# A change to a kernel

A Trainium2 kernel in Tile. Each change is traced through the code before it is run; then its result is given, and at the end why.

## The inputs

From the reference program:

~~~python
kernel_name = 'mk_gnn_preln_d1_gnn_r8_c1a144'
def setup_inputs(seed: int=0):
    np.random.seed(seed)
    _w = jnp.asarray
    def _rec_inputs():
        import jax
        import jax.numpy as jnp
        _gk = jax.random.key(seed)
        x = -0.0005121 + 1.001 * jax.random.normal(jax.random.fold_in(_gk, 1), (12500, 64), jnp.float32)
        _s = jax.random.randint(jax.random.fold_in(_gk, 2), (200000,), 0, 12500, jnp.int32)
        _d = jax.random.randint(jax.random.fold_in(_gk, 3), (200000,), 0, 12500, jnp.int32)
        _loop = jnp.arange(12500, dtype=jnp.int32)
        src = jnp.concatenate([_s, _d, _loop])
        dst = jnp.concatenate([_d, _s, _loop])
        _o = jnp.argsort(dst, stable=True)
        src = src[_o]
        dst = dst[_o]
        edge_attr_32 = -9.77346e-05 + 0.999888 * jax.random.normal(jax.random.fold_in(_gk, 12), (412500, 32), jnp.float32)
        return (x, src, dst, edge_attr_32)
    x, src, dst, edge_attr_32 = _rec_inputs()
    def _L0_gnn_setup():
        import jax, jax.numpy as jnp
        import numpy as np
        N_NODES = 6250
        N_EDGES = 200000
        NODE_DIM = 64
        EDGE_DIM = 32
        UNITS = 64
        def _glorot(key, shape):
            fan_in, fan_out = (shape[0], shape[1])
            lim = jnp.sqrt(6.0 / (fan_in + fan_out))
            return jax.random.uniform(key, shape, jnp.float32, -lim, lim)
        key = jax.random.key(seed)
        ks = jax.random.split(key, 16)
        msg_in = 2 * NODE_DIM + EDGE_DIM
        upd_in = NODE_DIM + UNITS
        return {'node_features': jax.random.normal(ks[0], (N_NODES, NODE_DIM), jnp.float32), 'edge_features': jax.random.normal(ks[1], (N_EDGES, EDGE_DIM), jnp.float32), 'senders': jax.random.randint(ks[2], (N_EDGES,), 0, N_NODES, jnp.int32), 'receivers': jnp.sort(jax.random.randint(ks[3], (N_EDGES,), 0, N_NODES, jnp.int32)), 'W1': _glorot(ks[4], (msg_in, UNITS)), 'b1': jnp.zeros((UNITS,), jnp.float32), 'W2': _glorot(ks[5], (UNITS, UNITS)), 'b2': jnp.zeros((UNITS,), jnp.float32), 'Wa1': _glorot(ks[6], (msg_in, UNITS)), 'ba1': jnp.zeros((UNITS,), jnp.float32), 'Wa2': _glorot(ks[7], (UNITS, 1)), 'ba2': jnp.zeros((1,), jnp.float32), 'Wu1': _glorot(ks[8], (upd_in, UNITS)), 'bu1': jnp.zeros((UNITS,), jnp.float32), 'Wu2': _glorot(ks[9], (UNITS, UNITS)), 'bu2': jnp.zeros((UNITS,), jnp.float32)}
    _L0_gnn_all = _L0_gnn_setup()
    _L0_gnn_in = {k: v for k, v in _L0_gnn_all.items() if k in ('W1', 'b1', 'W2', 'b2', 'Wa1', 'ba1', 'Wa2', 'ba2', 'Wu1', 'bu1', 'Wu2', 'bu2')}
    del _L0_gnn_all
    return {'x': x, 'src': src, 'dst': dst, 'edge_attr_32': edge_attr_32, 'L0_gnn_W1': _L0_gnn_in['W1'], 'L0_gnn_b1': _L0_gnn_in['b1'], 'L0_gnn_W2': _L0_gnn_in['W2'], 'L0_gnn_b2': _L0_gnn_in['b2'], 'L0_gnn_Wa1': _L0_gnn_in['Wa1'], 'L0_gnn_ba1': _L0_gnn_in['ba1'], 'L0_gnn_Wa2': _L0_gnn_in['Wa2'], 'L0_gnn_ba2': _L0_gnn_in['ba2'], 'L0_gnn_Wu1': _L0_gnn_in['Wu1'], 'L0_gnn_bu1': _L0_gnn_in['bu1'], 'L0_gnn_Wu2': _L0_gnn_in['Wu2'], 'L0_gnn_bu2': _L0_gnn_in['bu2']}
~~~

## The kernel

This version passes the check below. Parts that the changes do not touch are left out, as marked.

~~~python
from contextlib import ExitStack
import concourse.bass as bass
import concourse.tile as tile
from concourse import bass_isa, mybir
from concourse._compat import with_exitstack
from concourse.masks import make_identity
F32 = mybir.dt.float32
I32 = mybir.dt.int32
AF = mybir.ActivationFunctionType
ALU = mybir.AluOpType
AX = mybir.AxisListType
ENG = mybir.EngineType
PSUM = bass.MemoryType.PSUM
DRAM = bass.MemoryType.DRAM
P = 128
D = 64
DE = 32
U = 64
C = 2 * U
S1 = U + 1
K = 8
G = 16
R = 32
SHIFT = 8
W = R + SHIFT
WR = 64
H = K // 2
E2 = H * P
B = 4
NQ = 4
TABLES = 4
EPS = 1e-5
NEG = -3.0e38
BIG = 3.0e38
WHY = "a receiver's number; windows past the last node are padded"
@with_exitstack
def gnn_kernel(ctx: ExitStack, tc: tile.TileContext, n_edges, x, src, dst, dst_row, first, edge,
               W1, b1, W2, b2, Wa1, ba1, Wa2, ba2, Wu1, bu1, Wu2, bu2, out):
    nc = tc.nc
    NB = x.shape[0] // P
    T = src.shape[1]
    NG = T // K
    NP = NB * P
    CB = 14 if NB % 14 == 0 else 1
    full = n_edges // P
    const = ctx.enter_context(tc.tile_pool(name="const", bufs=1))
    dram = ctx.enter_context(tc.tile_pool(name="dram", bufs=1, space=DRAM))
    ts_d = dram.tile([NP, C], F32, name="ts_d")
    tr_d = dram.tile([NP + WR, C], F32, name="tr_d")
    hT_d = dram.tile([D, NB, P], F32, name="hT_d")
    bu_d = dram.tile([U, NB, P], F32, name="bu_d")
    xb_d = dram.tile([NP, D], F32, name="xb_d")
    ident = const.tile([P, P], F32, name="ident")
    make_identity(nc, ident)
    w_node = const.tile([D + 1, 2 * C + U], F32, name="w_node")
    nc.vector.memset(w_node[D:D + 1, C:2 * C], 0.0)
    nc.sync.dma_start(w_node[:D, 0:U], Wa1[0:D, :])
    nc.sync.dma_start(w_node[:D, U:C], W1[0:D, :])
    nc.sync.dma_start(w_node[D:D + 1, 0:U], ba1[None, :])
    nc.sync.dma_start(w_node[D:D + 1, U:C], b1[None, :])
    nc.scalar.dma_start(w_node[:D, C:C + U], Wa1[D:2 * D, :])
    nc.scalar.dma_start(w_node[:D, C + U:2 * C], W1[D:2 * D, :])
    nc.scalar.dma_start(w_node[:D, 2 * C:], Wu1[0:D, :])
    nc.scalar.dma_start(w_node[D:D + 1, 2 * C:], bu1[None, :])
    nc.vector.tensor_scalar(w_node[:, 0:2 * C], w_node[:, 0:2 * C], 0.5, None, op0=ALU.mult)
    we = const.tile([P, C], F32, name="we")
    nc.vector.memset(we, 0.0)
    for r in (0, 64, 96):
        nc.scalar.dma_start(we[r:r + DE, 0:U], Wa1[2 * D:, :])
        nc.scalar.dma_start(we[r:r + DE, U:], W1[2 * D:, :])
    nc.vector.tensor_scalar(we, we, 0.5, None, op0=ALU.mult)
    src_sb = const.tile([P, T], I32, name="src_sb")
    base_sb = const.tile([1, NG + 1], I32, name="base_sb")
    nc.scalar.dma_start(base_sb[:, :NG], first)
    def across(ap, n, name, dtype=F32, parts=P):
        t = const.tile([parts, n], dtype, name=name)
        nc.scalar.dma_start(t, bass.AP(tensor=ap.tensor, offset=ap.offset, ap=[[0, parts], [1, n]]))
        return t
    wa2 = across(Wa2, U, "wa2")
    ba2_c = across(ba2, 1, "ba2_c")
    bu2_r = across(bu2, D, "bu2_r")
    w2b = const.tile([S1, U], F32, name="w2b")
    nc.scalar.dma_start(w2b[:U, :], W2)
    nc.scalar.dma_start(w2b[U:S1, :], b2[None, :])
    wu1a = const.tile([U, U], F32, name="wu1a")
    nc.scalar.dma_start(wu1a, Wu1[D:, :])
    wu2 = const.tile([U, D], F32, name="wu2")
    nc.scalar.dma_start(wu2, Wu2)
    iota_w = const.tile([P, 2, W], F32, name="iota_w")
    nc.gpsimd.iota(iota_w, pattern=[[-SHIFT, 2], [1, W]], base=0, channel_multiplier=0,
                   allow_small_or_imprecise_dtypes=True)
    iota_p = const.tile([P, 1], F32, name="iota_p")
# ... lines 93 to 95 left out
    real = const.tile([P, K], F32, name="real")
# ... lines 97 to 99 left out
    unreal = const.tile([P, K], F32, name="unreal")
    nc.vector.tensor_scalar(unreal, real, 1.0, BIG, op0=ALU.subtract, op1=ALU.mult)
    zero = const.tile([P, P], F32, name="zero")
    nc.vector.memset(zero, 0.0)
    nc.scalar.dma_start(tr_d[NP:, :], zero[:WR, :])
    dloc = const.tile([P, T], F32, name="dloc")
    bj = const.tile([WR, NG, 2], F32, name="bj")
    far = const.tile([P, 3], F32, name="far")
    wrong = const.tile([P, 1], I32, name="wrong")
    gather = ctx.enter_context(tc.tile_pool(name="gather", bufs=8))
    with tc.tile_pool(name="node1", bufs=1) as node1, \
            tc.tile_pool(name="node", bufs=2) as node, \
            tc.tile_pool(name="node_ps", bufs=2, space=PSUM) as node_ps:
        x_v = x.rearrange("(p b) d -> p b d", b=NB)
        xcs = []
        for c in range(0, NB, CB):
            xc = node.tile([P, CB, D], F32, name="xc", bufs=3)
# ... lines 117 to 119 left out
        dst_sb = node1.tile([P, T], I32, name="dst_sb")
        nc.sync.dma_start(dst_sb, dst)
        base_p = node1.tile([P, NG], I32, name="base_p")
        nc.sync.dma_start(base_p, bass.AP(tensor=first.tensor, offset=first.offset,
                                          ap=[[0, P], [1, NG]]))
        hT = node1.tile([D + 1, NB, P], F32, name="hT")
        nc.gpsimd.memset(hT[D:D + 1], 1.0)
        def windows():
            nc.vector.tensor_tensor(dloc.rearrange("p (g k) -> p g k", k=K),
                                    dst_sb.rearrange("p (g k) -> p g k", k=K),
                                    base_p[:, :, None].to_broadcast([P, NG, K]), ALU.subtract)
            last4 = dloc.rearrange("p (g k) -> p g k", k=K)[:, :, H:]
            nc.vector.tensor_scalar(last4, last4, -float(SHIFT), None, op0=ALU.add)
            for h in range(2):
                nc.vector.tensor_scalar(bj[:, :, h], base_p[:WR, :], iota_p[:WR], float(SHIFT * h),
                                        op0=ALU.add, op1=ALU.add)
            fall = node1.tile([P, NG - 1], F32, name="fall")
            nc.vector.tensor_tensor(fall, base_p[:, :NG - 1], base_p[:, 1:], ALU.subtract)
            nc.vector.tensor_reduce(far[:, 2:3], fall, AX.X, ALU.max)
        for c in range(0, NB, CB):
# ... lines 140 to 142 left out
            mean = node.tile([P, CB], F32, name="mean")
            nc.vector.tensor_reduce(mean, xc, AX.X, ALU.add)
            nc.vector.tensor_scalar(mean, mean, 1.0 / D, None, op0=ALU.mult)
            xm = node.tile([P, CB, D], F32, name="xm")
            nc.vector.tensor_tensor(xm, xc, mean[:, :, None].to_broadcast([P, CB, D]), ALU.subtract)
            sq = node.tile([P, CB, D], F32, name="sq")
            nc.scalar.activation(sq, xm, AF.Square)
            rstd = node.tile([P, CB], F32, name="rstd")
# ... lines 151 to 154 left out
            h = node.tile([P, CB, D], F32, name="h")
            nc.vector.scalar_tensor_tensor(h, xm, 0.0, rstd[:, :, None].to_broadcast([P, CB, D]),
                                           op0=ALU.max, op1=ALU.mult)
            ts = node.tile([P, CB, C], F32, name="ts")
            for b in range(0, CB, 4):
                n = min(4, CB - b)
                pt = node_ps.tile([D, 4, P], F32, name="pt")
                for i in range(n):
                    nc.tensor.transpose(pt[:, i, :], h[:, b + i, :], ident)
                nc.vector.tensor_copy(hT[:D, c + b:c + b + n, :], pt[:, :n, :])
                pn = node_ps.tile([P, 4, C], F32, name="pn")
                for i in range(n):
                    nc.tensor.matmul(pn[:, i, :], hT[:, c + b + i, :], w_node[:, 0:C],
                                     start=True, stop=True)
                nc.scalar.copy(ts[:, b:b + n, :], pn[:, :n, :])
            nc.sync.dma_start(ts_d.rearrange("(p b) f -> p b f", b=NB)[:, c:c + CB, :], ts)
            nc.scalar.dma_start(hT_d[:, c:c + CB, :], hT[:D, c:c + CB, :])
        for c in range(0, NB, CB):
            tr = node.tile([P, CB, C], F32, name="tr")
            for b in range(0, CB, 4):
                n = min(4, CB - b)
                pn = node_ps.tile([P, 4, C], F32, name="pn")
                for i in range(n):
                    tc.keep_in_program_order(
                        nc.tensor.matmul(pn[:, i, :], hT[:, c + b + i, :], w_node[:, C:2 * C],
                                         start=True, stop=True))
                nc.vector.tensor_copy(tr[:, b:b + n, :], pn[:, :n, :])
            nc.scalar.dma_start(tr_d[:NP, :].rearrange("(p b) f -> p b f", b=NB)[:, c:c + CB, :], tr)
    one_pass(tc, n_edges, locals())
    again = nc.values_load(wrong[0:1, 0:1], min_val=0, max_val=1,
                           skip_runtime_bounds_check_because="it is the outcome of a comparison")
    with tc.If(again > 0):
        general(tc, n_edges, locals(), dst)
def node_bias(tc, b, v, work, ps):
    nc = tc.nc
    NB, w_node = v["NB"], v["w_node"]
    n = min(4, NB - b)
    hb = work.tile([D + 1, 4, P], F32, name="hb")
    nc.vector.memset(hb[D:, :, :], 1.0)
    nc.sync.dma_start(hb[:D, :n, :], v["hT_d"][:, b:b + n, :])
    pb = ps.tile([P, 4, P], F32, name="mt")
    nc.tensor.matmul(pb[:U, :n, :], w_node[:, 2 * C:], hb[:, :n, :], start=True, stop=True)
    bu = work.tile([U, 4, P], F32, name="bu")
    nc.scalar.copy(bu[:, :n, :], pb[:U, :n, :])
    nc.sync.dma_start(v["bu_d"][:, b:b + n, :], bu[:, :n, :])
def node_rest(tc, b, v, work):
    nc = tc.nc
    NB = v["NB"]
    n = min(4, NB - b)
    xt = work.tile([P, 4, P], F32, name="hb")[:, :n, :D]
    nc.sync.dma_start(xt, v["x"].rearrange("(p b) d -> p b d", b=NB)[:, b:b + n, :])
    nc.vector.tensor_tensor(xt, xt, v["bu2_r"][:, None, :].to_broadcast([P, n, D]), ALU.add)
    nc.sync.dma_start(v["xb_d"].rearrange("(p b) d -> p b d", b=NB)[:, b:b + n, :], xt)
def one_pass(tc, n_edges, v):
    nc = tc.nc
    NB, T, NG, NP, CB = (v[k] for k in ("NB", "T", "NG", "NP", "CB"))
    ident, iota_w, bj, dloc, src_sb, base_sb, real, unreal, far, wrong = (
        v[k] for k in ("ident", "iota_w", "bj", "dloc", "src_sb", "base_sb", "real", "unreal",
                       "far", "wrong"))
    ts_d, tr_d, bu_d, edge, dst_row = (v[k] for k in ("ts_d", "tr_d", "bu_d", "edge", "dst_row"))
    wa2, ba2_c, w2b, wu1a, wu2, we, gather = (
        v[k] for k in ("wa2", "ba2_c", "w2b", "wu1a", "wu2", "we", "gather"))
    ACTS, WINS, AHEAD = 8, 3, 2
    starts = list(range(0, NG - 1, B)) + [NG - 1]
    NS = len(starts)
    batch = [sum(1 for i in starts if i <= g) - 1 for g in range(NG)]
    size = [e - i for i, e in zip(starts, starts[1:] + [NG])]
    pin = tc.keep_in_program_order
    with ExitStack() as ctx:
        keep = ctx.enter_context(tc.tile_pool(name="keep", bufs=1))
        sums = keep.tile([P, NP + W], F32, name="sums")
        nmax = keep.tile([P, NS + 1], F32, name="nmax")
        nc.vector.memset(nmax[:, 0:1], BIG)
        scale = keep.tile([P, NS], F32, name="scale")
        total = keep.tile([P, 1], F32, name="total")
        nc.vector.memset(total, 0.0)
        start = keep.tile([P, 1], F32, name="start")
        nc.vector.memset(start[0:U], 0.0)
        nc.vector.memset(start[U:], BIG)
        wu2h = keep.tile([P, 2, D], F32, name="wu2h")
        nc.vector.memset(wu2h, 0.0)
        for h in range(2):
            nc.scalar.dma_start(wu2h[h * U:(h + 1) * U, h, :], wu2)
        nc.vector.tensor_scalar(wu2h, wu2h, 0.5, None, op0=ALU.mult)
        w2u = keep.tile([S1, U], F32, name="w2u")
        acts = [keep.tile([P, K, S1], F32, name=f"acts{i}") for i in range(ACTS)]
        for a in acts:
            nc.vector.memset(a[:, :, U:S1], 1.0)
        wins = [keep.tile([P, 2, 2, C], F32, name=f"wins{i}") for i in range(WINS)]
        for w in wins:
            nc.vector.memset(w, 0.0)
            for r in range(2):
                rows = slice(WR + r * DE, WR + (r + 1) * DE)
                nc.vector.tensor_copy(w[rows, :, r, :], we[rows, None, :].to_broadcast([DE, 2, C]))
        with tc.tile_pool(name="work2", bufs=2) as work2, \
                tc.tile_pool(name="small", bufs=3) as small, \
                tc.tile_pool(name="pre_ps", bufs=AHEAD + 1, space=PSUM) as pre_ps, \
                tc.tile_pool(name="one_ps", bufs=1, space=PSUM) as one_ps:
            pes, gss, lgs, ps_, psums, sps, pps, ohs, ees, mts = ({} for _ in range(10))
            w2t_ps = one_ps.tile([P, 4, P], F32, name="mt")[:U, 0, :S1]
            nc.tensor.transpose(w2t_ps, w2b, ident[:S1, :S1])
            w2t = small.tile([U, S1], F32, name="w2t", bufs=1)
            nc.vector.tensor_copy(w2t, w2t_ps)
            w2u_ps = one_ps.tile([P, 4, P], F32, name="mt")[:S1, 0, :U]
# ... lines 259 to 261 left out
            tr_w = bass.AP(tensor=tr_d.tensor, offset=tr_d.offset,
                           ap=[[C, NP + WR - SHIFT], [SHIFT * C, 2], [1, C]])
            def registers(g, engine, at):
                n = min(NQ, NG - g)
                _, regs = nc.values_load_multi_w_load_instructions(
                    base_sb[0:1, g:g + n], engines=[engine], min_val=0, max_val=NP - 1,
                    skip_runtime_bounds_check_because=WHY)
                for i in range(n):
                    at[g + i] = regs[i]
            def load(g):
# ... lines 272 to 274 left out
                gs = gss[g] = gather.tile([P, K, C], F32, name="gs")
# ... lines 276 to 279 left out
                if g % NQ == 0:
                    n = min(NQ, NG - g) * E2
                    eo = work2.tile([P, NQ, E2], F32, name="eo")
                    db = work2.tile([WR, NQ, E2], I32, name="db")
                    for i in range(g, min(g + NQ, NG)):
                        ees[i] = eo[:, i - g, :], db[:, i - g, :]
                    nc.sync.dma_start(eo.rearrange("p g e -> p (g e)")[WR:, :n],
                                      edge[:, g * E2:g * E2 + n])
                    for r in range(2):
                        nc.sync.dma_start(
                            db.rearrange("p g e -> p (g e)")[r * R:(r + 1) * R, :n],
                            bass.AP(tensor=dst_row.tensor, offset=dst_row[r:r + 1, g * E2:].offset,
                                    ap=[[0, R], [1, n]]))
                eo, db = ees.pop(g)
                win = wins[g % WINS]
                for r in range(2):
                    nc.sync.dma_start(win[r * R:(r + 1) * R, :, r, :],
                                      tr_w[bass.ds(at_sp[g], R), :, :])
                pin(nc.vector.tensor_tensor(
                    eo[:WR, :].rearrange("p (h e) -> p h e", h=2),
                    db.rearrange("p (h e) -> p h e", h=2),
                    bj[:, g, :, None].to_broadcast([WR, 2, E2 // 2]), ALU.is_equal))
                pe = pes[g] = pre_ps.tile([P, K, C], F32, name="pe")
                for q in range(H):
                    pin(nc.tensor.matmul(pe[:, 2 * q:2 * q + 2, :], eo[:, q * P:(q + 1) * P],
                                         win[:, q // 2, :, :], start=True, stop=True))
            def begin(g):
                pin(nc.vector.tensor_tensor(gss[g], pes[g], gss[g], ALU.add))
                pin(nc.scalar.activation(pes[g], gss[g], AF.Tanh))
            def end(g):
                s = batch[g]
                if g == starts[s]:
                    lgs[s] = small.tile([P, B * K], F32, name="lg")
                gs, th = gss.pop(g), pes.pop(g)
                pin(nc.vector.scalar_tensor_tensor(acts[g % ACTS][:, :, 0:U], th[:, :, U:C], 1.0,
                                                   gs[:, :, U:C], op0=ALU.add, op1=ALU.mult))
                att = work2.tile([P, K, U], F32, name="att")
                pin(nc.vector.scalar_tensor_tensor(att, th[:, :, 0:U], 1.0, gs[:, :, 0:U],
                                                   op0=ALU.add, op1=ALU.mult))
                pin(nc.vector.tensor_tensor(att, att, wa2[:, None, :].to_broadcast([P, K, U]),
                                            ALU.mult))
                k = (g - starts[s]) * K
                pin(nc.vector.tensor_reduce(lgs[s][:, k:k + K], att, AX.X, ALU.add))
                if g == starts[s] + size[s] - 1:
                    mts[s] = top(s)
            def top(s):
                n = size[s] * K
                lg = lgs[s]
                pin(nc.vector.tensor_tensor(lg[:, :n], lg[:, :n], ba2_c.to_broadcast([P, n]), ALU.add))
                if s == NS - 1:
                    pin(nc.vector.tensor_tensor(lg[:, n - K:n], lg[:, n - K:n], real, ALU.mult))
                    pin(nc.vector.tensor_tensor(lg[:, n - K:n], lg[:, n - K:n], unreal, ALU.add))
                mx = small.tile([P, 1], F32, name="mx")
                pin(nc.vector.tensor_reduce(mx, lg[:, :n], AX.X, ALU.max))
                mt = one_ps.tile([P, 4, P], F32, name="mt")[:, 0, :]
                pin(nc.tensor.transpose(mt, mx.to_broadcast([P, P]), ident))
                return mt
            def weigh(s):
                n = size[s] * K
                gm = small.tile([P, 1], F32, name="gm")
                pin(nc.vector.tensor_reduce(gm, mts.pop(s), AX.X, ALU.max, negate=True))
                pin(nc.vector.tensor_tensor(nmax[:, s + 1:s + 2], gm, nmax[:, s:s + 1], ALU.min))
                fall = small.tile([P, 1], F32, name="fall")
                pin(nc.vector.tensor_tensor(fall, nmax[:, s + 1:s + 2], nmax[:, s:s + 1], ALU.subtract))
                pin(nc.scalar.activation(scale[:, s:s + 1], fall, AF.Exp))
                p = ps_[s] = small.tile([P, B * K], F32, name="p")
                psum = small.tile([P, 1], F32, name="psum")
                pin(nc.scalar.activation(p[:, :n], lgs.pop(s)[:, :n], AF.Exp, bias=nmax[:, s + 1:s + 2],
                                         accum_out=psum))
                psums[s] = psum
            def same(g):
                oh = ohs[g] = work2.tile([P, K, W], F32, name="oh")
                pin(nc.vector.tensor_tensor(
                    oh.rearrange("p (h k) w -> p h k w", h=2),
                    dloc[:, g * K:(g + 1) * K].rearrange("p (h k) -> p h k", h=2)[:, :, :, None]
                    .to_broadcast([P, 2, H, W]),
                    iota_w[:, :, None, :].to_broadcast([P, 2, H, W]), ALU.is_equal))
            def by_node(g):
                k = (g - starts[batch[g]]) * K
                wt = work2.tile([P, K, W], F32, name="wt")
                pin(nc.vector.tensor_tensor(
                    wt, ohs.pop(g), ps_[batch[g]][:, k:k + K, None].to_broadcast([P, K, W]), ALU.mult))
                sp = sps[g] = one_ps.tile([S1, W], F32, name="sp")
                for j in range(K):
                    pin(nc.tensor.matmul(sp, acts[g % ACTS][:, j, :], wt[:, j, :],
                                         start=j == 0, stop=j == K - 1))
            def out_of(g):
                sp = sps[g]
                ss = sps[g] = work2.tile([S1, W], F32, name="ss")
                pin(nc.scalar.copy(ss, sp))
            def project(g):
                pp = pps[g] = one_ps.tile([P, 4, P], F32, name="mt")[:U, 0, :W]
                pin(nc.tensor.matmul(pp, w2u, sps.pop(g), start=True, stop=True))
            def put(g):
                if g % NQ == 0:
                    registers(g, ENG.DVE, at_dve)
# ... lines 376 to 378 left out
                if g == starts[s]:
                    pin(nc.vector.scalar_tensor_tensor(here, here, scale[:U, s:s + 1], pp,
                                                       op0=ALU.mult, op1=ALU.add))
                else:
                    pin(nc.vector.tensor_tensor(here, here, pp, ALU.add))
                pin(nc.vector.tensor_copy(sums[U:, bass.ds(at_dve[g], W)],
                                          nmax[U:, s + 1:s + 2].to_broadcast([P - U, W])))
            at, weighed = [None, None], [0]
            def weigh_upto(s):
                while weighed[0] <= s:
                    weigh(weighed[0])
                    weighed[0] += 1
            def sum_up(g):
                one, two = at
                if one is not None:
                    out_of(one)
                yield
                if two is not None:
                    put(two)
                yield
                if one is not None:
                    project(one)
                if g is not None:
                    s = batch[g]
                    weigh_upto(s)
                    same(g)
                    if g == starts[s]:
                        pin(nc.vector.scalar_tensor_tensor(total, total, scale[:, s:s + 1],
                                                           psums.pop(s), op0=ALU.mult, op1=ALU.add))
                    by_node(g)
                at[:] = g, one
                yield
            for g in range(AHEAD):
                load(g)
            done = 0
            for g in range(NG):
                more = None
                if done <= g - B - 1 and g < NG - 1 or g == NG - 2 and done < starts[batch[g]]:
                    more, done = sum_up(done), done + 1
                begin(g)
                if more:
                    next(more)
                if g < 4:
                    w = -(-(NP + W) // 4)
                    piece = sums[:, g * w:min((g + 1) * w, NP + W)]
                    pin(nc.scalar.activation(piece, start.to_broadcast([P, piece.shape[1]]), AF.Copy))
                if more:
                    next(more)
                if g + AHEAD < NG:
                    load(g + AHEAD)
                if more:
                    next(more)
                end(g)
                if batch[g] and g == starts[batch[g]]:
                    weigh_upto(batch[g] - 1)
                if g >= NG - 3:
                    upto = starts[batch[g]] - 1 if g == NG - 3 else g + 1
                    for i in list(range(done, upto)) + [None, None] * (g > NG - 3):
                        for _ in sum_up(i):
                            pass
                    done = max(done, upto)
                if g == min(30, NG):
                    pin(nc.vector.tensor_reduce(far[:, 0:1], dloc, AX.X, ALU.max))
                    pin(nc.vector.tensor_scalar(far[:, 0:1], far[:, 0:1], -float(R - 1), None,
                                                op0=ALU.add))
                if g == min(40, NG):
                    pin(nc.vector.tensor_reduce(far[:, 1:2], dloc, AX.X, ALU.min, negate=True))
                if g >= 16 and g // 4 - 4 < -(-NB // 4):
                    if g % 4 == 2:
                        node_bias(tc, (g // 4 - 4) * 4, v, work2, one_ps)
                    elif g % 4 == 0:
                        node_rest(tc, (g // 4 - 4) * 4, v, work2)
        with tc.tile_pool(name="upd1", bufs=1) as upd1, \
                tc.tile_pool(name="upd", bufs=3) as work, \
                tc.tile_pool(name="upd_ps", bufs=3, space=PSUM) as upd_ps:
            xb_v = v["xb_d"].rearrange("(p b) d -> p b d", b=NB)
            out_v = v["out"].rearrange("(p b) d -> p b d", b=NB)
            sv = sums[:, :NP].rearrange("f (p b) -> f b p", b=NB)
            last = nmax[:, NS:NS + 1]
            ones = upd1.tile([P, P], F32, name="ones")
            nc.vector.memset(ones, 1.0)
            all_ps = upd_ps.tile([P, P], F32, name="worst_ps", bufs=1)
            nc.tensor.matmul(all_ps[:, 0:1], ones, total, start=True, stop=True)
            inv = upd1.tile([P, 1], F32, name="inv")
            nc.vector.reciprocal(inv, all_ps[:, 0:1])
            assert NB % 2 == 0
            for c in range(0, NB, 2 * H):
                n = min(H, (NB - c) // 2)
                bu = work.tile([P, H, P], F32, name="bu_in")
                for h in range(2):
                    nc.sync.dma_start(bu[h * U:(h + 1) * U, :n, :], bu_d[:, c + h * n:c + (h + 1) * n, :])
                xb = work.tile([P, 2 * H, D], F32, name="xb")
                nc.sync.dma_start(xb[:, :2 * n, :], xb_v[:, c:c + 2 * n, :])
                fac = work.tile([U, 2 * H, P], F32, name="fac", bufs=2)
                nc.scalar.activation(fac[:, :2 * n, :], sv[U:, c:c + 2 * n, :], AF.Exp, bias=last[U:],
                                     scale=-1.0)
                uT = work.tile([P, H, P], F32, name="uT")
                for h in range(2):
                    cols = slice(h * n, (h + 1) * n)
                    nc.vector.scalar_tensor_tensor(
                        uT[h * U:(h + 1) * U, :n, :], sv[:U, c + h * n:c + (h + 1) * n, :], inv[:U],
                        fac[:, cols, :], op0=ALU.mult, op1=ALU.mult)
                nc.vector.tensor_tensor(uT[:, :n, :], uT[:, :n, :], bu[:, :n, :], ALU.add)
                th = work.tile([P, H, P], F32, name="th", bufs=2)
                nc.scalar.activation(th[:, :n, :], uT[:, :n, :], AF.Tanh, scale=0.5)
                nc.vector.scalar_tensor_tensor(uT[:, :n, :], th[:, :n, :], 1.0, uT[:, :n, :],
                                               op0=ALU.add, op1=ALU.mult)
                po = upd_ps.tile([P, H, 2, D], F32, name="po")
                for i in range(n):
                    nc.tensor.matmul(po[:, i, :, :], uT[:, i, :], wu2h, start=True, stop=True)
                res = work.tile([P, 2 * H, D], F32, name="res")
                nc.vector.tensor_tensor(res[:, :2 * n, :].rearrange("p (h i) d -> p i h d", h=2),
                                        po[:, :n, :, :],
                                        xb[:, :2 * n, :].rearrange("p (h i) d -> p i h d", h=2), ALU.add)
                nc.sync.dma_start(out_v[:, c:c + 2 * n, :], res[:, :2 * n, :])
            worst = upd1.tile([P, 1], F32, name="worst")
            nc.vector.tensor_reduce(worst, far, AX.X, ALU.max)
            worst_ps = upd_ps.tile([P, P], F32, name="worst_ps", bufs=1)
            nc.tensor.transpose(worst_ps, worst.to_broadcast([P, P]), ident)
            nc.vector.tensor_reduce(worst, worst_ps, AX.X, ALU.max)
            two = [work.tile([P, 2 * H, D], F32, name="res") for _ in range(3)]
            for t in two:
                nc.vector.tensor_scalar(t[:, 0, 0:1], worst, 0.0, None, op0=ALU.is_gt)
            nc.vector.tensor_tensor(two[0][:, 0, 0:1], two[0][:, 0, 0:1], two[1][:, 0, 0:1], ALU.max)
            nc.vector.tensor_tensor(wrong, two[0][:, 0, 0:1], two[2][:, 0, 0:1], ALU.max)
def general(tc, n_edges, v, dst):
    nc = tc.nc
    NB, T, NG, NP, CB, full = (v[k] for k in ("NB", "T", "NG", "NP", "CB", "full"))
    ident, src_sb, ts_d, tr_d, edge, dram = (
        v[k] for k in ("ident", "src_sb", "ts_d", "tr_d", "edge", "dram"))
    wa2, ba2_c, bu2_r, w2b, wu1a, wu2, bu_d, w_edge = (
        v[k] for k in ("wa2", "ba2_c", "bu2_r", "w2b", "wu1a", "wu2", "bu_d", "we"))
    with ExitStack() as ctx:
        keep = ctx.enter_context(tc.tile_pool(name="keep_g", bufs=1))
        act_d = dram.tile([P, T, S1], F32, name="act_d")
        sum_d = [dram.tile([NP + P, S1], F32, name=f"sum_d{r}") for r in range(TABLES)]
        before = keep.tile([P, P], F32, name="before")
        nc.vector.memset(before, 1.0)
        nc.gpsimd.affine_select(before, before, pattern=[[-1, P]], compare_op=ALU.is_gt, fill=0.0,
                                base=0, channel_multiplier=1)
        spare = keep.tile([P, 1], F32, name="spare")
        nc.gpsimd.iota(spare, pattern=[[0, 1]], base=NP, channel_multiplier=1,
                       allow_small_or_imprecise_dtypes=True)
        dst_sb = keep.tile([P, T], I32, name="dst_g")
        nc.sync.dma_start(dst_sb, dst)
        dstf = keep.tile([P, T], F32, name="dstf")
        nc.vector.tensor_copy(dstf, dst_sb)
        logit = keep.tile([P, T], F32, name="logit")
        zero = keep.tile([P, 9 * S1], F32, name="zero_g")
        nc.vector.memset(zero, 0.0)
        rows = (NP + P) // P
        for r in range(TABLES):
            flat = sum_d[r].rearrange("(p b) f -> p (b f)", p=P)
            for b in range(0, rows, 9):
                n = min(9, rows - b) * S1
                nc.scalar.dma_start(flat[:, b * S1:b * S1 + n], zero[:, :n])
        with tc.tile_pool(name="bu_g", bufs=2) as work, \
                tc.tile_pool(name="bu_g_ps", bufs=2, space=PSUM) as bu_ps:
            for b in range(0, NB, 4):
                node_bias(tc, b, v, work, bu_ps)
        with tc.tile_pool(name="gather_g", bufs=2) as gather, \
                tc.tile_pool(name="edge_g", bufs=2) as work, \
                tc.tile_pool(name="edge_g_ps", bufs=2, space=PSUM) as edge_ps:
            for g in range(0, T, G):
                ng = min(G, T - g)
                et = work.tile([DE, 2, G // 2 * P], F32, name="et")
# ... lines 545 to 547 left out
                act = work.tile([P, G, S1], F32, name="act")
                nc.vector.memset(act[:, :, U:S1], 1.0)
                for k in range(0, ng, K):
                    gs = gather.tile([P, K, C], F32, name="gs_g")
                    gd = gather.tile([P, K, C], F32, name="gd_g")
# ... lines 553 to 558 left out
                    pe = edge_ps.tile([P, K, C], F32, name="pe_g")
# ... lines 560 to 566 left out
                    att = work.tile([P, K, U], F32, name="att_g")
# ... lines 568 to 576 left out
        top = keep.tile([P, 1], F32, name="top")
        nc.vector.tensor_reduce(top, logit, AX.X, ALU.max)
        top_all = keep.tile([P, 1], F32, name="top_all")
        nc.gpsimd.partition_all_reduce(top_all, top, P, bass_isa.ReduceOp.max)
        nc.vector.tensor_scalar(top_all, top_all, -1.0, None, op0=ALU.mult)
        nc.scalar.activation(logit, logit, AF.Exp, bias=top_all)
        total = keep.tile([P, 1], F32, name="total_g")
        nc.vector.tensor_reduce(total, logit, AX.X, ALU.add)
        inv = keep.tile([P, 1], F32, name="inv_g")
        nc.gpsimd.partition_all_reduce(inv, total, P, bass_isa.ReduceOp.add)
        nc.vector.reciprocal(inv, inv)
        with tc.tile_pool(name="sums_g", bufs=2) as work, \
                tc.tile_pool(name="sums_g_ps", bufs=2, space=PSUM) as sums_ps:
            for g in range(0, T, G):
                ng = min(G, T - g)
                act = work.tile([P, G, S1], F32, name="act")
                nc.sync.dma_start(act[:, :ng, :], act_d[:, g:g + ng, :])
                for k in range(0, ng, K):
                    t = g + k
                    mine = dstf[:, t:t + K]
                    row = sums_ps.tile([P, K, P], F32, name="row")
                    for j in range(K):
                        nc.tensor.transpose(row[:, j, :], dstf[:, t + j:t + j + 1].to_broadcast([P, P]), ident)
                    same = work.tile([P, K, P], F32, name="same")
                    nc.vector.tensor_tensor(same, row, mine[:, :, None].to_broadcast([P, K, P]), ALU.is_equal)
                    weight = work.tile([P, K, P], F32, name="weight")
# ... lines 603 to 605 left out
                    later = work.tile([P, K], F32, name="later")
                    nc.vector.tensor_reduce(later, same, AX.X, ALU.max)
                    away = work.tile([P, K], F32, name="away")
                    nc.vector.tensor_scalar(away, mine, -1.0, spare, op0=ALU.mult, op1=ALU.add)
                    nc.vector.tensor_tensor(away, away, later, ALU.mult)
                    to = work.tile([P, K], I32, name="to")
                    nc.vector.tensor_tensor(to, away, mine, ALU.add)
                    ps = sums_ps.tile([P, K, P], F32, name="ps_g")
# ... lines 614 to 616 left out
                    sm = work.tile([P, K, S1], F32, name="sm")
# ... lines 618 to 626 left out
        with tc.tile_pool(name="upd_g", bufs=2) as work, \
                tc.tile_pool(name="upd_g_ps", bufs=2, space=PSUM) as upd_ps:
            for c in range(0, NB, CB):
                part = work.tile([P, TABLES, CB, S1], F32, name="part")
# ... lines 631 to 634 left out
                xc = work.tile([P, CB, D], F32, name="xc_g")
                nc.sync.dma_start(xc, x_v[:, c:c + CB, :])
                res = work.tile([P, CB, D], F32, name="res_g")
                for b in range(0, CB, 4):
                    n = min(4, CB - b)
                    pa = upd_ps.tile([S1, 4, P], F32, name="pa")
                    for i in range(n):
                        nc.tensor.transpose(pa[:, i, :], part[:, 0, b + i, :], ident)
                    sT = work.tile([S1, 4, P], F32, name="sT")
                    nc.vector.tensor_copy(sT[:, :n, :], pa[:, :n, :])
                    pg = upd_ps.tile([U, 4, P], F32, name="pg")
                    nc.tensor.matmul(pg[:, :n, :], w2b, sT[:, :n, :], start=True, stop=True)
                    aT = work.tile([U, 4, P], F32, name="aT")
                    nc.vector.tensor_scalar(aT[:, :n, :], pg[:, :n, :], inv[:U], None, op0=ALU.mult)
                    pu = upd_ps.tile([U, 4, P], F32, name="pu_g")
                    nc.tensor.matmul(pu[:, :n, :], wu1a, aT[:, :n, :], start=True, stop=True)
                    uT = work.tile([U, 4, P], F32, name="uT_g")
                    bb = work.tile([U, 4, P], F32, name="bb_g")
# ... lines 653 to 655 left out
                    po = upd_ps.tile([P, 4, D], F32, name="po_g")
# ... lines 657 to 662 left out
_WEIGHTS = ["W1", "b1", "W2", "b2", "Wa1", "ba1", "Wa2", "ba2", "Wu1", "bu1", "Wu2", "bu2"]
def kernel(x, src, dst, edge_attr_32, **weights):
# ... lines 665 to 667 left out
    x, src, dst, edge = (np.asarray(a) for a in (x, src, dst, edge_attr_32))
    n, e = x.shape[0], src.shape[0]
    nb = -(-n // P)
    t = -(-e // (P * K)) * K
    def padded(a, rows, mode="constant"):
        return np.pad(a, [(0, rows - a.shape[0])] + [(0, 0)] * (a.ndim - 1), mode=mode)
    dst_row = padded(dst, t * P, "edge")
# ... lines 675 to 687 left out
    args = [nc.dram_tensor(k, v.shape, mybir.dt.from_np(v.dtype), kind="ExternalInput").ap()
            for k, v in arrays.items()]
    out = nc.dram_tensor("out_0_dram", (nb * P, D), F32, kind="ExternalOutput").ap()
# ... lines 691 to 695 left out
~~~

## The check

Each version is built for the chip and then run in the instruction-level simulator with its race detector on. The run must end, and the outputs must be finite and agree with the reference within bounds. A version can fail by a data race, a semaphore race, a deadlock, NaN or inf, wrong values, a read of memory that it has not written, or a refusal by the build. The simulator fills memory that was never written with NaN and refuses most reads of bytes that still belong to an earlier tile. Tile gives a tile its slot at its first write; tiles of one tag take their slots in the order in which the code first writes them, while other ready work may be reordered; a deadlock over slots is found when the kernel is built.

## Change 1, to the kernel above

~~~diff
--- before.py
+++ after.py
@@ -49,6 +49,7 @@
     tr_d = dram.tile([NP + WR, C], F32, name="tr_d")
     hT_d = dram.tile([D, NB, P], F32, name="hT_d")
     bu_d = dram.tile([U, NB, P], F32, name="bu_d")
+    bq_d = dram.tile([U, NP], F32, name="bq_d")
     xb_d = dram.tile([NP, D], F32, name="xb_d")
     ident = const.tile([P, P], F32, name="ident")
     make_identity(nc, ident)
@@ -185,7 +186,7 @@
                            skip_runtime_bounds_check_because="it is the outcome of a comparison")
     with tc.If(again > 0):
         general(tc, n_edges, locals(), dst)
-def node_bias(tc, b, v, work, ps):
+def node_bias(tc, b, v, work, ps, quads=False):
     nc = tc.nc
     NB, w_node = v["NB"], v["w_node"]
     n = min(4, NB - b)
@@ -195,8 +196,12 @@
     pb = ps.tile([P, 4, P], F32, name="mt")
     nc.tensor.matmul(pb[:U, :n, :], w_node[:, 2 * C:], hb[:, :n, :], start=True, stop=True)
     bu = work.tile([U, 4, P], F32, name="bu")
-    nc.scalar.copy(bu[:, :n, :], pb[:U, :n, :])
-    nc.sync.dma_start(v["bu_d"][:, b:b + n, :], bu[:, :n, :])
+    if quads and n == 4:
+        nc.scalar.copy(bu.rearrange("u b p -> u (b p)").rearrange("u (p b) -> u b p", b=4), pb[:U])
+    else:
+        nc.scalar.copy(bu[:, :n, :], pb[:U, :n, :])
+    to = v["bq_d"].rearrange("u (b p) -> u b p", p=P) if quads else v["bu_d"]
+    nc.sync.dma_start(to[:, b:b + n, :], bu[:, :n, :])
 def node_rest(tc, b, v, work):
     nc = tc.nc
     NB = v["NB"]
@@ -211,11 +216,11 @@
     ident, iota_w, bj, dloc, src_sb, base_sb, real, unreal, far, wrong = (
         v[k] for k in ("ident", "iota_w", "bj", "dloc", "src_sb", "base_sb", "real", "unreal",
                        "far", "wrong"))
-    ts_d, tr_d, bu_d, edge, dst_row = (v[k] for k in ("ts_d", "tr_d", "bu_d", "edge", "dst_row"))
+    ts_d, tr_d, bq_d, edge, dst_row = (v[k] for k in ("ts_d", "tr_d", "bq_d", "edge", "dst_row"))
     wa2, ba2_c, w2b, wu1a, wu2, we, gather = (
         v[k] for k in ("wa2", "ba2_c", "w2b", "wu1a", "wu2", "we", "gather"))
     ACTS, WINS, AHEAD = 8, 3, 2
-    starts = list(range(0, NG - 1, B)) + [NG - 1]
+    starts = list(range(0, NG - 3, B)) + [NG - 3, NG - 2, NG - 1]
     NS = len(starts)
     batch = [sum(1 for i in starts if i <= g) - 1 for g in range(NG)]
     size = [e - i for i, e in zip(starts, starts[1:] + [NG])]
@@ -311,8 +316,11 @@
                 if g == starts[s]:
                     lgs[s] = small.tile([P, B * K], F32, name="lg")
                 gs, th = gss.pop(g), pes.pop(g)
-                pin(nc.vector.scalar_tensor_tensor(acts[g % ACTS][:, :, 0:U], th[:, :, U:C], 1.0,
-                                                   gs[:, :, U:C], op0=ALU.add, op1=ALU.mult))
+                def message():
+                    pin(nc.vector.scalar_tensor_tensor(acts[g % ACTS][:, :, 0:U], th[:, :, U:C], 1.0,
+                                                       gs[:, :, U:C], op0=ALU.add, op1=ALU.mult))
+                if g < NG - 1:
+                    message()
                 att = work2.tile([P, K, U], F32, name="att")
                 pin(nc.vector.scalar_tensor_tensor(att, th[:, :, 0:U], 1.0, gs[:, :, 0:U],
                                                    op0=ALU.add, op1=ALU.mult))
@@ -322,6 +330,8 @@
                 pin(nc.vector.tensor_reduce(lgs[s][:, k:k + K], att, AX.X, ALU.add))
                 if g == starts[s] + size[s] - 1:
                     mts[s] = top(s)
+                if g == NG - 1:
+                    message()
             def top(s):
                 n = size[s] * K
                 lg = lgs[s]
@@ -413,10 +423,12 @@
             done = 0
             for g in range(NG):
                 more = None
-                if done <= g - B - 1 and g < NG - 1 or g == NG - 2 and done < starts[batch[g]]:
+                if done <= g - B - 1 or g >= NG - 3 and done < g:
                     more, done = sum_up(done), done + 1
+                if more and g == NG - 1:
+                    next(more)
                 begin(g)
-                if more:
+                if more and g < NG - 1:
                     next(more)
                 if g < 4:
                     w = -(-(NP + W) // 4)
@@ -431,21 +443,30 @@
                 end(g)
                 if batch[g] and g == starts[batch[g]]:
                     weigh_upto(batch[g] - 1)
-                if g >= NG - 3:
-                    upto = starts[batch[g]] - 1 if g == NG - 3 else g + 1
-                    for i in list(range(done, upto)) + [None, None] * (g > NG - 3):
+                if g >= NG - 4:
+                    upto = g + (-3, -1, 0, 1)[g - NG + 4]
+                    for i in list(range(done, upto)) + [None, None] * (g == NG - 1):
                         for _ in sum_up(i):
                             pass
                     done = max(done, upto)
+                if g == NG - 2:
+                    weigh_upto(batch[g])
                 if g == min(30, NG):
                     pin(nc.vector.tensor_reduce(far[:, 0:1], dloc, AX.X, ALU.max))
                     pin(nc.vector.tensor_scalar(far[:, 0:1], far[:, 0:1], -float(R - 1), None,
                                                 op0=ALU.add))
                 if g == min(40, NG):
                     pin(nc.vector.tensor_reduce(far[:, 1:2], dloc, AX.X, ALU.min, negate=True))
+                if g == min(44, NG):
+                    worst = small.tile([P, 1], F32, name="worst", bufs=1)
+                    pin(nc.vector.tensor_reduce(worst, far, AX.X, ALU.max))
+                    worst_ps = one_ps.tile([P, 4, P], F32, name="mt")[:, 0, :]
+                    pin(nc.tensor.transpose(worst_ps, worst.to_broadcast([P, P]), ident))
+                    pin(nc.vector.tensor_reduce(worst, worst_ps, AX.X, ALU.max))
+                    pin(nc.vector.tensor_scalar(wrong, worst, 0.0, None, op0=ALU.is_gt))
                 if g >= 16 and g // 4 - 4 < -(-NB // 4):
                     if g % 4 == 2:
-                        node_bias(tc, (g // 4 - 4) * 4, v, work2, one_ps)
+                        node_bias(tc, (g // 4 - 4) * 4, v, work2, one_ps, quads=True)
                     elif g % 4 == 0:
                         node_rest(tc, (g // 4 - 4) * 4, v, work2)
         with tc.tile_pool(name="upd1", bufs=1) as upd1, \
@@ -453,54 +474,45 @@
                 tc.tile_pool(name="upd_ps", bufs=3, space=PSUM) as upd_ps:
             xb_v = v["xb_d"].rearrange("(p b) d -> p b d", b=NB)
             out_v = v["out"].rearrange("(p b) d -> p b d", b=NB)
-            sv = sums[:, :NP].rearrange("f (p b) -> f b p", b=NB)
+            sv = sums[:, :NP].rearrange("f (p b) -> f p b", b=NB)
             last = nmax[:, NS:NS + 1]
             ones = upd1.tile([P, P], F32, name="ones")
             nc.vector.memset(ones, 1.0)
-            all_ps = upd_ps.tile([P, P], F32, name="worst_ps", bufs=1)
+            all_ps = upd_ps.tile([P, P], F32, name="all_ps", bufs=1)
             nc.tensor.matmul(all_ps[:, 0:1], ones, total, start=True, stop=True)
             inv = upd1.tile([P, 1], F32, name="inv")
             nc.vector.reciprocal(inv, all_ps[:, 0:1])
-            assert NB % 2 == 0
+            assert NB % (2 * H) in (0, 2)
             for c in range(0, NB, 2 * H):
                 n = min(H, (NB - c) // 2)
-                bu = work.tile([P, H, P], F32, name="bu_in")
+                bu = work.tile([P, P * H], F32, name="bu_in")[:, :P * n]
                 for h in range(2):
-                    nc.sync.dma_start(bu[h * U:(h + 1) * U, :n, :], bu_d[:, c + h * n:c + (h + 1) * n, :])
+                    nc.sync.dma_start(bu[h * U:(h + 1) * U], bq_d[:, (c + h * n) * P:(c + (h + 1) * n) * P])
                 xb = work.tile([P, 2 * H, D], F32, name="xb")
                 nc.sync.dma_start(xb[:, :2 * n, :], xb_v[:, c:c + 2 * n, :])
-                fac = work.tile([U, 2 * H, P], F32, name="fac", bufs=2)
-                nc.scalar.activation(fac[:, :2 * n, :], sv[U:, c:c + 2 * n, :], AF.Exp, bias=last[U:],
-                                     scale=-1.0)
-                uT = work.tile([P, H, P], F32, name="uT")
+                fac = work.tile([U, P * 2 * H], F32, name="fac", bufs=2)[:, :P * 2 * n].rearrange(
+                    "u (p b) -> u p b", b=2 * n)
+                nc.scalar.activation(fac, sv[U:, :, c:c + 2 * n], AF.Exp, bias=last[U:], scale=-1.0)
+                uT = work.tile([P, P * H], F32, name="uT")[:, :P * n]
+                uv = uT.rearrange("u (p b) -> u p b", b=n)
                 for h in range(2):
-                    cols = slice(h * n, (h + 1) * n)
                     nc.vector.scalar_tensor_tensor(
-                        uT[h * U:(h + 1) * U, :n, :], sv[:U, c + h * n:c + (h + 1) * n, :], inv[:U],
-                        fac[:, cols, :], op0=ALU.mult, op1=ALU.mult)
-                nc.vector.tensor_tensor(uT[:, :n, :], uT[:, :n, :], bu[:, :n, :], ALU.add)
-                th = work.tile([P, H, P], F32, name="th", bufs=2)
-                nc.scalar.activation(th[:, :n, :], uT[:, :n, :], AF.Tanh, scale=0.5)
-                nc.vector.scalar_tensor_tensor(uT[:, :n, :], th[:, :n, :], 1.0, uT[:, :n, :],
-                                               op0=ALU.add, op1=ALU.mult)
+                        uv[h * U:(h + 1) * U], sv[:U, :, c + h * n:c + (h + 1) * n], inv[:U],
+                        fac[:, :, h * n:(h + 1) * n], op0=ALU.mult, op1=ALU.mult)
+                nc.vector.tensor_tensor(uT, uT, bu, ALU.add)
+                th = work.tile([P, P * H], F32, name="th", bufs=2)[:, :P * n]
+                nc.scalar.activation(th, uT, AF.Tanh, scale=0.5)
+                nc.vector.scalar_tensor_tensor(uT, th, 1.0, uT, op0=ALU.add, op1=ALU.mult)
                 po = upd_ps.tile([P, H, 2, D], F32, name="po")
                 for i in range(n):
-                    nc.tensor.matmul(po[:, i, :, :], uT[:, i, :], wu2h, start=True, stop=True)
+                    nc.tensor.matmul(po[:, i, :, :], uv[:, :, i], wu2h, start=True, stop=True)
                 res = work.tile([P, 2 * H, D], F32, name="res")
                 nc.vector.tensor_tensor(res[:, :2 * n, :].rearrange("p (h i) d -> p i h d", h=2),
                                         po[:, :n, :, :],
                                         xb[:, :2 * n, :].rearrange("p (h i) d -> p i h d", h=2), ALU.add)
                 nc.sync.dma_start(out_v[:, c:c + 2 * n, :], res[:, :2 * n, :])
-            worst = upd1.tile([P, 1], F32, name="worst")
-            nc.vector.tensor_reduce(worst, far, AX.X, ALU.max)
-            worst_ps = upd_ps.tile([P, P], F32, name="worst_ps", bufs=1)
-            nc.tensor.transpose(worst_ps, worst.to_broadcast([P, P]), ident)
-            nc.vector.tensor_reduce(worst, worst_ps, AX.X, ALU.max)
-            two = [work.tile([P, 2 * H, D], F32, name="res") for _ in range(3)]
-            for t in two:
-                nc.vector.tensor_scalar(t[:, 0, 0:1], worst, 0.0, None, op0=ALU.is_gt)
-            nc.vector.tensor_tensor(two[0][:, 0, 0:1], two[0][:, 0, 0:1], two[1][:, 0, 0:1], ALU.max)
-            nc.vector.tensor_tensor(wrong, two[0][:, 0, 0:1], two[2][:, 0, 0:1], ALU.max)
+            for _ in range(3):
+                pin(nc.vector.memset(work.tile([P, 2 * H, D], F32, name="res")[:, 0, 0:1], 0.0))
 def general(tc, n_edges, v, dst):
     nc = tc.nc
     NB, T, NG, NP, CB, full = (v[k] for k in ("NB", "T", "NG", "NP", "CB", "full"))
~~~

### Trace

1. The diff, in order.
 - `bq_d` [64, NP] is a new DRAM tile.
 - `node_bias` gains `quads`: a strided ScalarE copy into `bu`, and a store to `bq_d`.
 - `one_pass` takes `bq_d`. `starts` now ends in three one-group batches.
 - `end`: the last group's message product moves behind `top`.
 - Main loop: new conditions for `more`, the position of the first `next`, `upto` and the drain. `weigh_upto(batch[g])` is added at NG-2.
 - At g == 44 there is a new `worst` (small) and a `worst_ps` of name "mt" in `one_ps`, and `wrong` is written there.
 - Update phase: `sv`, `fac`, `uT`, `th` and `bu` become p-major, the matmul takes a strided stationary operand, and `all_ps` is renamed. The old `worst` block is replaced by three memsets on `res` tiles.

2. Sizes. 12500 nodes give NB = 98 and NP = 12544. 412500 edges give NG = 403 and T = 3224. `starts` is 0, 4, ..., 396, 400, 401, 402, so NS = 103. `nmax` and `scale` follow NS. Batch 99 holds 396..399; batches 100, 101 and 102 hold one group each.

3. `bq_d` layout. Do writer and reader agree? For b = 0..92, `bu` holds column 4p+i, and the store fills columns 128b to 128b+511. The reader at c = 0, h = 1 takes columns 512..1023, 4p+i for blocks 4..7, and `uv` uses b=4. For b = 96, n = 2, the plain copy leaves block 96 and then block 97. At c = 96, n = 1, each half reads one block of 128. They agree. The writer runs at g = 18, 22, ..., 114, and 25 trips cover 98 blocks. `general` calls `node_bias` without `quads`, so its `bu_d` is written before its own use.

4. Update operands. For c = 96, `fac` is [64,128,2] and `uv` is [128,128,1]; all slices match. The two SBUF tensor inputs of the product, `sv[:U]` and `fac`, both start at partition 0, so the unequal-quadrant hazard does not arise. `uv[:, :, i]` has partitions in dim 0 and a later step of n elements inside one row, a legal pattern. `po` is 512 fp32, one bank; three of those plus `all_ps` make four banks. This closes.

5. Does `wrong` have its inputs at g == 44? `far[:, 2:3]` comes from `windows`, `far[:, 0:1]` from g = 30 and `far[:, 1:2]` from g = 40. All three columns are written first in program order. The values are sound.

6. PSUM in the main phase. `pe` is [P, 8, 128] fp32, two banks, times AHEAD+1 = 3, six banks. `sp` takes one and "mt" takes one, which makes eight. "mt" therefore has exactly one slot, shared in the main loop by `top`, `project`, `node_bias` and now `worst_ps`.

7. Who holds "mt" at the end of g = 44? Since g = 5 the loop starts one `sum_up` per trip with done = g-5. At g = 44 that is `sum_up(39)`, entered with at = [38, 37]. It runs `out_of(38)`, `put(37)`, `project(38)` and `by_node(39)`, and leaves at = [39, 38]. `project(38)` wrote `pps[38]` into "mt". Its reader is `put(38)`, at the second stage of `sum_up(40)`, in iteration 45. So `pps[38]` is live across the end of iteration 44.

8. Can the new transpose get the slot? `worst_ps` is first written by `pin(nc.tensor.transpose(worst_ps, ...))`, after `pps[38]` in tag order. It needs the VectorE read `pin(nc.vector.tensor_tensor(here, here, pp, ALU.add))` of `put(38)`. Before that read, in VectorE program order, stands `pin(nc.vector.tensor_reduce(worst, worst_ps, AX.X, ALU.max))`, which needs the transpose. Both VectorE instructions go through `tc.keep_in_program_order`. Hence reduce waits for transpose, transpose for the slot, slot for `put(38)`, and `put(38)`, if the pins bind the whole traced order, for its place behind reduce. The cycle is closed. 38 is no batch start (38 % 4 = 2), so `put(38)` takes the printed `else` branch; the missing lines of `put` do not alter that read.

9. Why does `top` escape this in an ordinary trip? At g = 43, `top(10)` also follows a live `pps[37]`, but its reader `weigh(10)` comes at the end of g = 44, behind `put(37)`. The next `project(38)` waits for `weigh(10)`, and nothing VectorE does before `weigh(10)` needs `project(38)`. So a pinned transpose is safe when its reader follows the pending `put` and nothing VectorE does before that reader needs the next `project`; the new reduce precedes that `put`. `node_bias` borrows the slot too, but its matmul and its ScalarE copy are not pinned and can move behind `put`.

10. The new tail under the same rule. At g = 399, `sum_up(394)` leaves done = 395, and `end(399)` issues `top(99)`. Then `upto` = 396 runs `sum_up(395)`: `put(393)`, and `project(394)`, which waits for the "mt" of `top(99)`. `weigh_upto(98)` does nothing new. At g = 400, `sum_up(396)` runs `put(394)` in its second stage and `weigh(99)` only in its third. `put(394)` needs `project(394)`, which needs the read in `weigh(99)`, pinned behind `put(394)`. That is a second cycle of the same kind.

11. Did the old tail have it? There 400 and 401 formed one batch. `weigh(99)` ran at the end of g = 400 before its extra calls, and at g = 401 `sum_up(400)` did `put(398)`, `project(399)`, then `weigh(100)`, before `put(399)`. Neither cycle existed, so the new schedule introduces it.

12. Remaining places. The delayed `message()` at g = 402 writes `acts[402 % 8]` before `by_node(402)` reads it. At g = 402, running `out_of` ahead of `begin` reads a finished `sp`. The final memsets write one column of `res` slots and nothing reads them; `wrong` keeps its value from g = 44. These close.

13. Weighing. Layout and operand changes hold. The first fault met is the "mt" slot at g = 44, followed by the one at g = 399/400. Both rest on pinned order being binding per engine and on the single slot, so they do not depend on timing. The forecast is a deadlock over slots, found at the build. The remaining doubt is whether the pin is strict.

Verdict before the run: it deadlocks (chance of passing: 14 in 100).

### Result

The version deadlocked.

~~~text
DeadlockException: Deadlock detected!
Tile mt_28602 (needed by I-28603, InstMatmult from kernel.py::382) is waiting for a slot of tag 'mt' (without tag= or offset=, a tile's tag is its name) of pool 'one_ps' (bufs=1); all of that tag's slots are held by mt_28596.
If the tiles on a line above must be live at the same time, raise bufs= for their tag or give some of them another tag.
  line 703, in kernel: with tile.TileContext(nc) as tc:
~~~

## Trying a fix

Step 10 names this: mt_28602 is the tile of `project(394)`, whose matmul is line 382, and mt_28596 is that of `top(99)`. The same slip recurs at g = 400 (`top(100)`, `project(396)`, `put(396)`), and step 8's order at g = 44 is mended too.

~~~diff
--- before.py
+++ after.py
@@ -449,7 +449,6 @@
                         for _ in sum_up(i):
                             pass
+                        weigh_upto(batch[g])
                     done = max(done, upto)
-                if g == NG - 2:
-                    weigh_upto(batch[g])
                 if g == min(30, NG):
                     pin(nc.vector.tensor_reduce(far[:, 0:1], dloc, AX.X, ALU.max))
@@ -463,4 +462,5 @@
                     worst_ps = one_ps.tile([P, 4, P], F32, name="mt")[:, 0, :]
                     pin(nc.tensor.transpose(worst_ps, worst.to_broadcast([P, P]), ident))
+                if g == min(45, NG):
                     pin(nc.vector.tensor_reduce(worst, worst_ps, AX.X, ALU.max))
                     pin(nc.vector.tensor_scalar(wrong, worst, 0.0, None, op0=ALU.is_gt))
~~~

Each tail `weigh` now follows the `put` that frees the slot for `top` and precedes the `put` that needs the waiting `project`: 393/394, 395/396, 398/399. At g = 45 the reduce stands behind `put(38)` and before `put(39)`, as `weigh` does for `top`. Earlier weighing keeps at most three `p` and `lg` tiles, which their slots hold. The risk is a fault in the update phase that the build had hidden. Chance of passing: 83 in 100.

The patched version passed the check.

The run confirms that the patched version passes; it was not run on a chip. The patch cures the reported fault by moving `weigh` calls; the tail keeps its one-group batches and its rewritten trips. It also has `wrong` written one trip later. Neither the g = 400 cycle nor the `min(45, NG)` hunk was tested alone, so a need for that hunk is not proven. The printed lines show no other place to mend.

## Why change 1 failed

The deciding rule: where the pins bind the whole traced order, a pinned reader that frees a slot must not stand, on its engine, behind a pinned instruction that needs the slot's next tile. The single slot is in the message, the pins are in the code. Before the change the closing extra calls began one trip later, behind the `weigh_upto` of that trip, and the `worst` transpose wrote under another PSUM tag, shared only with `all_ps`, in the update phase.

On a chip. The build stops while the instructions are being ordered, so no program exists and nothing reaches a chip.

The trace in hindsight. The verdict was right; step 10 decided it, naming the reported pair. Step 13 is false: "The first fault met is the "mt" slot at g = 44". The message reports the matmul of `project` at the tail, not the `worst_ps` transpose. Step 7 and the first three dependencies listed in step 8 recount correctly, but step 8's "The cycle is closed." is false by the report: the one slot is held by a tile that comes after `worst_ps` in the order of the tag, so the ordering had passed g = 44 and `put(38)` was not held behind the reduce. Why it could pass there stays open; the patched version has the reduce at `min(45, NG)`, and no run tried it without. The trace missed the like cycle at g = 400, which the first try named. The result fits pins that bind in the tail. Step 10 takes `pp` in `put(394)` to be the tile of `project(394)`; the line of `put` that binds `pp` is left out, and the rest of the reported cycle is printed.

To carry over. When a change re-times calls around a one-slot tag, list that tag's tiles in order and check that each pinned reader that frees the slot precedes, on its engine, every pinned instruction needing the next tile; do this for every trip of a rewritten tail.
